# Scan layer: the product ring is split per producing engine, and the tensor engine sums in a new order

A Trainium2 kernel in raw Bass, reviewed for correctness before it was run.

## The reference

~~~python
import numpy as np
import jax
import jax.numpy as jnp
def _softmax(x, axis=-1):
    return jax.nn.softmax(x, axis=axis)
def _gelu(x):
    return jax.nn.gelu(x, approximate=True)
def _silu(x):
    return jax.nn.silu(x)
def _sigmoid(x):
    return jax.nn.sigmoid(x)
def _layernorm(x, axis=-1, eps=1e-5):
    m = jnp.mean(x, axis=axis, keepdims=True)
    v = jnp.var(x, axis=axis, keepdims=True)
    return (x - m) / jnp.sqrt(v + eps)
def _scatter_add(tgt, idx, src, axis=0):
    return tgt.at[idx].add(src)
def _segment_sum(src, seg, n):
    return jax.ops.segment_sum(src, seg, n)
kernel_name = 'mk_conv_preact_d2_conv_nchw384_ac6828'
def setup_inputs(seed: int = 0):
    np.random.seed(seed)
    _w = jnp.asarray
    def _rec_inputs():
        import jax
        import jax.numpy as jnp
        _gk = jax.random.key(seed)
        x = -0.0001538 + 1 * jax.random.normal(jax.random.fold_in(_gk, 1), (4, 384, 64, 64), jnp.float32)
        return x
    x = _rec_inputs()
    def _L0_conv_setup():
        import jax, jax.numpy as jnp
        import numpy as np
        DIM = 384
        D_STATE = 16
        D_CONV = 4
        EXPAND = 2
        D_INNER = EXPAND * DIM
        DT_RANK = DIM // 16
        B_SZ, H_SP, W_SP = (4, 64, 64)
        def _silu(v):
            return v * jax.nn.sigmoid(v)
        key = jax.random.key(seed)
        ks = jax.random.split(key, 12)
        s = lambda k, shape, scale: jax.random.normal(k, shape, dtype=jnp.float32) * scale
        x = jax.random.normal(ks[0], (B_SZ, DIM, H_SP, W_SP), dtype=jnp.float32)
        inputs = {'x': x, 'ln_w': jnp.ones((DIM,), jnp.float32), 'ln_b': jnp.zeros((DIM,), jnp.float32), 'in_proj_w': s(ks[1], (2 * D_INNER, DIM), DIM ** (-0.5)), 'conv_w': s(ks[2], (D_INNER, 1, D_CONV), D_CONV ** (-0.5)), 'conv_b': s(ks[3], (D_INNER,), 0.02), 'x_proj_w': s(ks[4], (DT_RANK + 2 * D_STATE, D_INNER), D_INNER ** (-0.5)), 'dt_w': s(ks[5], (D_INNER, DT_RANK), DT_RANK ** (-0.5)), 'dt_b': s(ks[6], (D_INNER,), 0.5) - 4.0, 'A_log': jnp.log(jnp.broadcast_to(jnp.arange(1, D_STATE + 1, dtype=jnp.float32), (D_INNER, D_STATE))), 'D': jnp.ones((D_INNER,), jnp.float32), 'out_proj_w': s(ks[7], (DIM, D_INNER), D_INNER ** (-0.5))}
        return inputs
    _L0_conv_all = _L0_conv_setup()
    _L0_conv_in = {k: v for k, v in _L0_conv_all.items() if k in ('ln_w', 'ln_b', 'in_proj_w', 'conv_w', 'conv_b', 'x_proj_w', 'dt_w', 'dt_b', 'A_log', 'D', 'out_proj_w', )}
    del _L0_conv_all
    def _L1_conv_setup():
        import jax, jax.numpy as jnp
        import numpy as np
        NUM_HEADS = 8
        CHUNK = 64
        key = jax.random.key(seed)
        k1, k2, k3, k4 = jax.random.split(key, 4)
        B, C, H, W = (16, 384, 64, 64)
        x = jax.random.normal(k1, (B, C, H, W), dtype=jnp.float32)
        qkv_w = jax.random.normal(k2, (3 * C, C), dtype=jnp.float32) * C ** (-0.5)
        proj_w = jax.random.normal(k3, (C, C), dtype=jnp.float32) * C ** (-0.5)
        proj_b = jax.random.normal(k4, (C,), dtype=jnp.float32) * 0.02
        return {'x': x, 'qkv_w': qkv_w, 'proj_w': proj_w, 'proj_b': proj_b}
    _L1_conv_all = _L1_conv_setup()
    _L1_conv_in = {k: v for k, v in _L1_conv_all.items() if k in ('qkv_w', 'proj_w', 'proj_b', )}
    del _L1_conv_all
    return {
        "x": x,
        "L0_conv_ln_w": _L0_conv_in["ln_w"],
        "L0_conv_ln_b": _L0_conv_in["ln_b"],
        "L0_conv_in_proj_w": _L0_conv_in["in_proj_w"],
        "L0_conv_conv_w": _L0_conv_in["conv_w"],
        "L0_conv_conv_b": _L0_conv_in["conv_b"],
        "L0_conv_x_proj_w": _L0_conv_in["x_proj_w"],
        "L0_conv_dt_w": _L0_conv_in["dt_w"],
        "L0_conv_dt_b": _L0_conv_in["dt_b"],
        "L0_conv_A_log": _L0_conv_in["A_log"],
        "L0_conv_D": _L0_conv_in["D"],
        "L0_conv_out_proj_w": _L0_conv_in["out_proj_w"],
        "L1_conv_qkv_w": _L1_conv_in["qkv_w"],
        "L1_conv_proj_w": _L1_conv_in["proj_w"],
        "L1_conv_proj_b": _L1_conv_in["proj_b"],
    }
def reference(x, L0_conv_ln_w, L0_conv_ln_b, L0_conv_in_proj_w, L0_conv_conv_w, L0_conv_conv_b, L0_conv_x_proj_w, L0_conv_dt_w, L0_conv_dt_b, L0_conv_A_log, L0_conv_D, L0_conv_out_proj_w, L1_conv_qkv_w, L1_conv_proj_w, L1_conv_proj_b):
    import jax
    import jax.numpy as jnp
    def _L0_conv_ref(x, ln_w, ln_b, in_proj_w, conv_w, conv_b, x_proj_w, dt_w, dt_b, A_log, D, out_proj_w):
        import jax, jax.numpy as jnp
        import numpy as np
        DIM = 384
        D_STATE = 16
        D_CONV = 4
        EXPAND = 2
        D_INNER = EXPAND * DIM
        DT_RANK = DIM // 16
        B_SZ, H_SP, W_SP = (4, 64, 64)
        def _silu(v):
            return v * jax.nn.sigmoid(v)
        B, C, H, W = x.shape
        L = H * W
        xs = x.reshape(B, C, L).transpose(0, 2, 1)
        mu = jnp.mean(xs, axis=-1, keepdims=True)
        var = jnp.mean((xs - mu) ** 2, axis=-1, keepdims=True)
        xn = (xs - mu) * jax.lax.rsqrt(var + 1e-05) * ln_w + ln_b
        xz = jnp.einsum('blc,dc->bld', xn, in_proj_w)
        xb, z = jnp.split(xz, 2, axis=-1)
        xb_t = xb.transpose(0, 2, 1)
        xc = jax.lax.conv_general_dilated(xb_t, conv_w, window_strides=(1,), padding=[(D_CONV - 1, 0)], feature_group_count=D_INNER, dimension_numbers=('NCH', 'OIH', 'NCH'))
        xc = _silu(xc + conv_b[None, :, None]).transpose(0, 2, 1)
        x_dbl = jnp.einsum('bld,ed->ble', xc, x_proj_w)
        dt = x_dbl[..., :DT_RANK]
        Bm = x_dbl[..., DT_RANK:DT_RANK + D_STATE]
        Cm = x_dbl[..., DT_RANK + D_STATE:]
        dt = jax.nn.softplus(jnp.einsum('blr,dr->bld', dt, dt_w) + dt_b)
        A = -jnp.exp(A_log)
        def step(h, inp):
            dt_t, B_t, C_t, x_t = inp
            dA = jnp.exp(dt_t[:, :, None] * A[None])
            dBx = (dt_t * x_t)[:, :, None] * B_t[:, None, :]
            h = dA * h + dBx
            y_t = jnp.einsum('bdn,bn->bd', h, C_t)
            return (h, y_t)
        h0 = jnp.zeros((B, D_INNER, D_STATE), xc.dtype)
        seq = (jnp.moveaxis(dt, 1, 0), jnp.moveaxis(Bm, 1, 0), jnp.moveaxis(Cm, 1, 0), jnp.moveaxis(xc, 1, 0))
        _, ys = jax.lax.scan(step, h0, seq)
        y = jnp.moveaxis(ys, 0, 1) + xc * D
        y = y * _silu(z)
        out = jnp.einsum('bld,cd->blc', y, out_proj_w)
        return out.transpose(0, 2, 1).reshape(B, C, H, W)
    def _L1_conv_ref(x, qkv_w, proj_w, proj_b):
        import jax, jax.numpy as jnp
        import numpy as np
        NUM_HEADS = 8
        CHUNK = 64
        B, C, H, W = x.shape
        N = H * W
        nh = NUM_HEADS
        hd = C // nh
        scale = hd ** (-0.5)
        nc = N // CHUNK
        t = x.reshape(B, C, N).transpose(0, 2, 1)
        qkv = t @ qkv_w.T
        qkv = qkv.reshape(B, N, 3, nh, hd).transpose(2, 0, 3, 1, 4)
        q, k, v = (qkv[0], qkv[1], qkv[2])
        q = q.reshape(B, nh, nc, CHUNK, hd)
        k = k.reshape(B, nh, nc, CHUNK, hd)
        v = v.reshape(B, nh, nc, CHUNK, hd)
        scores = jnp.einsum('bhnqd,bhnkd->bhnqk', q, k) * scale
        attn = jax.nn.softmax(scores, axis=-1)
        out = jnp.einsum('bhnqk,bhnkd->bhnqd', attn, v)
        out = out.reshape(B, nh, N, hd).transpose(0, 2, 1, 3).reshape(B, N, C)
        out = out @ proj_w.T + proj_b
        return out.transpose(0, 2, 1).reshape(B, C, H, W)
    def _gn(v, G=32, eps=1e-5):
        B_, C_, H_, W_ = v.shape
        g = v.reshape(B_, G, C_ // G, H_, W_)
        m = jnp.mean(g, axis=(2, 3, 4), keepdims=True)
        s = jnp.var(g, axis=(2, 3, 4), keepdims=True)
        return ((g - m) / jnp.sqrt(s + eps)).reshape(v.shape)
    def _ln_c(v, eps=1e-6):
        m = jnp.mean(v, axis=1, keepdims=True)
        s = jnp.var(v, axis=1, keepdims=True)
        return (v - m) / jnp.sqrt(s + eps)
    def _ln_t(v, eps=1e-5):
        m = jnp.mean(v, axis=-1, keepdims=True)
        s = jnp.var(v, axis=-1, keepdims=True)
        return (v - m) / jnp.sqrt(s + eps)
    def _to_tokens(v):
        B_, C_, H_, W_ = v.shape
        return v.reshape(B_, C_, H_ * W_).transpose(0, 2, 1)
    def _from_tokens(t, like):
        B_, C_, H_, W_ = like.shape
        return t.transpose(0, 2, 1).reshape(B_, C_, H_, W_)
    x = x + _L0_conv_ref(_gn(x), L0_conv_ln_w, L0_conv_ln_b, L0_conv_in_proj_w, L0_conv_conv_w, L0_conv_conv_b, L0_conv_x_proj_w, L0_conv_dt_w, L0_conv_dt_b, L0_conv_A_log, L0_conv_D, L0_conv_out_proj_w)
    x = x + _L1_conv_ref(_gn(x), L1_conv_qkv_w, L1_conv_proj_w, L1_conv_proj_b)
    return x
_drawn_inputs = setup_inputs
def setup_inputs(seed=0):
    import zlib
    import numpy as np
    out = dict(_drawn_inputs(seed))
    spreads = {'L0_conv_ln_w': (1.0, 0.2), 'L0_conv_ln_b': (0.0, 0.1), 'L0_conv_D': (1.0, 0.6)}
    factors = {'L0_conv_conv_b': 6.926,
     'L0_conv_dt_b': 26.768,
     'L1_conv_proj_b': 27.816,
     'L0_conv_x_proj_w': 8.0,
     'L0_conv_dt_w': 8.0,
     'L0_conv_A_log': 8.0,
     'L1_conv_qkv_w': 8.0,
     'L1_conv_proj_w': 8.0}
    for name, (base, spread) in spreads.items():
        noise = np.random.default_rng([zlib.crc32(name.encode()), seed]).standard_normal(out[name].shape)
        drawn = base * np.exp(spread * noise) if base else spread * noise
        out[name] = jnp.asarray(drawn.astype(out[name].dtype))
    for name, factor in factors.items():
        out[name] = (out[name] * factor).astype(out[name].dtype)
    return out
~~~

## The kernel before

This version passed the check below.

Parts that the change does not touch are left out, as marked.

~~~python
from contextlib import ExitStack
import numpy as np
import concourse.bass as bass
from concourse import mybir
F32 = mybir.dt.float32
ALU = mybir.AluOpType
ACT = mybir.ActivationFunctionType
AX = mybir.AxisListType
P = 128
NBATCH, DIM, L = 4, 384, 4096
NJ = DIM // P
CH = 512
CPB = L // CH
NCH = NBATCH * CPB
DIN = 2 * DIM
ND = DIN // P
NS = 16
RANK = DIM // 16
NT = CH // P
HALO = 3
GROUP_PARTS = 4
HEADS, HD, WIN = 8, DIM // 8, 64
HP = 64
NU = HEADS // 2
BY_POOL = (2, 5, 8, 11)
BY_DVE = tuple(n for n in range(NS) if n not in BY_POOL)
NDV, NPL = len(BY_DVE), len(BY_POOL)
RH = 4
RC = 8
MEAN_AT, CENTRE_AT, OUT_AT, VAR_AT, NORM_AT = 5, 7, 7, NS + 4, NS + 9
IN_AT, IN_STEP = 2 * NS - 4, 3
CONV_AT = IN_AT + 4
X_AT = IN_AT + 12 * IN_STEP + 7
EXP_LN = "natural_log_exp_and_others"
C_SCAN, C_HCV, C_HCF, C_DBX, C_EXP, C_U, C_RES, C_JIT, C_ONE = 4, 4, RC, NS, NS, 1, NJ, 12, 1
C_ATT = 8
def build(nc, x, ln_w, ln_b, w_in, conv_w, conv_b, w_x, w_dt, dt_b, a_log, d_skip, w_out,
          w_q, w_k, w_v, w_p, proj_b, out):
    xc_d = nc.dram_tensor("xc_spill", (NCH + 1, P, ND, CH), F32).ap()
    z_d = nc.dram_tensor("z_spill", (NCH + 1, P, ND, CH), F32).ap()
    bc_d = nc.dram_tensor("bc_spill", (NCH + 1, 2 * NS, CH), F32).ap()
    x1_d = nc.dram_tensor("x1", (NCH + 1, P, NJ, CH), F32).ap()
    with ExitStack() as ctx:
        ident = ctx.enter_context(nc.sbuf_tensor("ident", [P, P], F32))
        quarter = ctx.enter_context(nc.sbuf_tensor("quarter", [P, P], F32))
        mean_w = ctx.enter_context(nc.sbuf_tensor("mean_w", [P, P], F32))
        eps_col = ctx.enter_context(nc.sbuf_tensor("eps_col", [P, 1], F32))
        stats = ctx.enter_context(nc.sbuf_tensor("stats", [P, (NCH + 1) * NJ * 6], F32))
        gsc = ctx.enter_context(nc.sbuf_tensor("gsc", [P, NCH], F32))
        gbi = ctx.enter_context(nc.sbuf_tensor("gbi", [P, NCH], F32))
        input_statistics(nc, x, ident, quarter, mean_w, eps_col, stats)
        group_affine(nc, "in", stats, quarter, eps_col, gsc, gbi)
        scan_layer(nc, x, ln_w, ln_b, w_in, conv_w, conv_b, w_x, w_dt, dt_b, a_log, d_skip, w_out,
                   xc_d, z_d, bc_d, x1_d, ident, mean_w, eps_col, stats, gsc, gbi)
        group_affine(nc, "mid", stats, quarter, eps_col, gsc, gbi)
        attention_layer(nc, x1_d, w_q, w_k, w_v, w_p, proj_b, out, ident, gsc, gbi)
def input_statistics(nc, x, ident, quarter, mean_w, eps_col, stats):
    RX = 4
    with ExitStack() as ctx:
        xt = ctx.enter_context(nc.sbuf_tensor("st_x", [P, RX, NJ, CH], F32))
        loaded = [ctx.enter_context(nc.semaphore(f"st_loaded{r}")) for r in range(RX)]
        done = ctx.enter_context(nc.semaphore("st_done"))
        made = ctx.enter_context(nc.semaphore("st_made"))
# ... lines 64 to 71 left out
        def _(dve):
            dve.sem_inc(done, RX * NJ)
            nc.vector.memset(stats[:, 0:NJ * 6], 0.0)
            nc.vector.memset(eps_col[:], 1e-5)
            nc.vector.memset(mean_w[:], 1.0 / DIM)
            with dve.Fori(0, NCH // RX) as g:
                for r in range(RX):
                    dve.wait_ge(loaded[r], g * 16 + 16)
                    for j in range(NJ):
                        at = (g * RX + (r + 1)) * (NJ * 6) + j * 6
                        nc.vector.bn_stats(stats[:, bass.ds(at, 6)], xt[:, r, j, :]).then_inc(done, 1)
        @block.gpsimd
        def _(pool):
            nc.gpsimd.memset(ident[:], 0.0).then_inc(made, 1)
            nc.gpsimd.memset(quarter[:], 1.0 / GROUP_PARTS).then_inc(made, 1)
            pool.wait_ge(made, 2)
            nc.gpsimd.affine_select(out=ident[:], in_=ident[:], compare_op=ALU.not_equal, fill=1.0,
                                    base=0, pattern=[[-1, P]], channel_multiplier=1).then_inc(made, 1)
            v = quarter[:].rearrange("p (g k) -> p g k", k=GROUP_PARTS)
            nc.gpsimd.affine_select(out=v, in_=v, compare_op=ALU.is_ge, fill=0.0, base=0,
                                    pattern=[[-GROUP_PARTS, P // GROUP_PARTS], [0, GROUP_PARTS]],
                                    channel_multiplier=1).then_inc(made, 1)
            pool.wait_ge(made, 4)
            nc.gpsimd.affine_select(out=v, in_=v, compare_op=ALU.is_ge, fill=0.0, base=GROUP_PARTS - 1,
                                    pattern=[[GROUP_PARTS, P // GROUP_PARTS], [0, GROUP_PARTS]],
                                    channel_multiplier=-1).then_inc(made, 1)
            pool.wait_ge(made, 5)
def group_affine(nc, tag, stats, quarter, eps_col, gsc, gbi):
    with ExitStack() as ctx:
        mv = ctx.enter_context(nc.sbuf_tensor(f"{tag}_mv", [P, NBATCH, 2], F32))
        dev = ctx.enter_context(nc.sbuf_tensor(f"{tag}_dev", [P, NBATCH], F32))
        sq = ctx.enter_context(nc.sbuf_tensor(f"{tag}_sq", [P, NBATCH], F32))
        mean = ctx.enter_context(nc.sbuf_tensor(f"{tag}_mean", [P, NBATCH], F32))
        rs = ctx.enter_context(nc.sbuf_tensor(f"{tag}_rs", [P, NBATCH], F32))
        bi = ctx.enter_context(nc.sbuf_tensor(f"{tag}_bi", [P, NBATCH], F32))
        pm = ctx.enter_context(nc.psum_tensor(f"{tag}_pm", [P, 512], F32))
        pv = ctx.enter_context(nc.psum_tensor(f"{tag}_pv", [P, 512], F32))
        dv = ctx.enter_context(nc.semaphore(f"{tag}_dv"))
        mm = ctx.enter_context(nc.semaphore(f"{tag}_mm"))
        ac = ctx.enter_context(nc.semaphore(f"{tag}_ac"))
        block = ctx.enter_context(nc.Block())
        @block.vector
        def _(dve):
# ... lines 115 to 122 left out
            dve.wait_ge(dv, 6)
            nc.vector.tensor_tensor(sq[:], dev[:], dev[:], ALU.mult).then_inc(dv, 1)
            dve.wait_ge(dv, 7)
            nc.vector.tensor_tensor(sq[:], sq[:], mv[:, :, 1], ALU.add).then_inc(dv, 1)
            dve.wait_ge(ac, 2)
            nc.vector.scalar_tensor_tensor(out=bi[:], in0=pm[:, 0:NBATCH], scalar=-1.0, in1=rs[:],
                                           op0=ALU.mult, op1=ALU.mult).then_inc(dv, 1)
            dve.wait_ge(dv, 9)
            for dst, src in ((gsc, rs), (gbi, bi)):
                wide = src[:].rearrange("p (b o) -> p b o", o=1).to_broadcast([P, NBATCH, CPB])
                nc.vector.tensor_copy(dst[:].rearrange("p (b c) -> p b c", c=CPB), wide).then_inc(dv, 1)
            dve.wait_ge(dv, 11)
        @block.tensor
        def _(pe):
            pe.wait_ge(dv, 5)
            nc.tensor.matmul(pm[:, 0:NBATCH], quarter[:], mean[:], start=True, stop=True).then_inc(mm, 1)
            pe.wait_ge(dv, 8)
            nc.tensor.matmul(pv[:, 0:NBATCH], quarter[:], sq[:], start=True, stop=True).then_inc(mm, 1)
        @block.scalar
        def _(act):
# ... lines 143 to 148 left out
def scan_layer(nc, x, ln_w, ln_b, w_in, conv_w, conv_b, w_x, w_dt, dt_b, a_log, d_skip, w_out,
               xc_d, z_d, bc_d, x1_d, ident, mean_w, eps_col, stats, gsc, gbi):
    with ExitStack() as ctx:
        def sb(name, shape):
            return ctx.enter_context(nc.sbuf_tensor(name, shape, F32))
        def sem(name):
            return ctx.enter_context(nc.semaphore(name))
# ... lines 156 to 171 left out
        xc = sb("xc", [P, ND, CH])
        zt = sb("zt", [P, 2, CH])
        rstd = zt[:, 0, :]
        squares = [zt[:, 0, :], zt[:, 1, :], xb[:, 0, 0:CH]]
        xd = sb("xd", [64, CH])
        sp_e = sb("sp_e", [P, CH])
        sp_l = sb("sp_l", [P, CH])
        sp_w = sb("sp_w", [P, CH])
        sp_r = sb("sp_r", [P, CH])
        dt = sb("dt", [P, 2, CH])
        u = sb("u", [P, 2, CH])
        xj = sb("xj", [P, 2, CH])
        zj = sb("zj", [P, 2, CH])
        dx = sb("dx", [P, CH])
        bb = sb("bb", [P, NS, CH])
        cc = sb("cc", [P, NS, CH])
        dbx = sb("dbx", [P, RH, CH])
        h = sb("h", [P, RH, CH])
        hc = sb("hc", [P, RC, CH])
        state = sb("state", [P, ND, NS])
        yt_s = sb("yt_s", [P, CH])
        yg = sb("yg", [P, ND, CH])
        def bank(name):
            return ctx.enter_context(nc.psum_tensor(name, [P, 512], F32))
        p_da = [bank("p_da0"), bank("p_da1")]
        p_yt = [bank("p_yt0"), bank("p_yt1")]
        p_yb = bank("p_yb")
        p_dt = bank("p_dt")
        p_g = [bank("p_g0"), bank("p_g1")]
        s_w = sem("weights_loaded")
        s_prep = sem("prepared")
        s_prepa = sem("prepared_act")
        s_prepm = sem("prepared_pe")
        s_exp = sem("exp_done")
        s_scan = sem("scan_done")
        s_hcv = sem("hc_dve")
        s_hcg = sem("hc_pool")
        s_hcf = sem("hc_used")
        s_state = sem("state_kept")
        s_dbx = sem("dbx_done")
        s_u = sem("u_done")
        s_jit = sem("softplus_act")
        s_dt = sem("softplus_dve")
        s_re = sem("softplus_pool")
        s_dtm = sem("dt_mm")
        s_dxu = sem("dx_used")
        s_yts = sem("yt_copied")
        s_yb = sem("yb_done")
        s_gate = sem("gated")
        s_om = sem("out_mm")
        s_res = sem("residual_done")
        s_stat = sem("stats_done")
        s_lna = sem("ln_act")
        s_lnm = sem("ln_mm")
        s_lnd = sem("ln_dve")
        s_im = sem("in_mm")
# ... lines 228 to 243 left out
        N_LOADS = 12
# ... lines 245 to 253 left out
        def _(sp):
# ... lines 255 to 257 left out
            for s in s_zjl:
                sp.sem_inc(s, C_ONE)
            def load_x(q, at):
                sp.wait_ge(s_lnd, q * 6)
# ... lines 262 to 272 left out
            def load_c(q, k):
                src = bc_d[q, NS + 4 * k:NS + 4 * k + 4, :].rearrange("(o n) t -> o n t", o=1).to_broadcast([P, 4, CH])
                sp.dma_start(cc[:, 4 * k:4 * k + 4, :], src).then_inc(s_cl[k], 16)
            def load_xj(i, d):
                m, r = i * ND + d, d % 2
                sp.compute_val(m * 6 - 8 + C_JIT)
                sp.compute_val(m)
                sp.compute_val(i * 16 + 16)
                sp.wait_ge(s_jit, m * 6 - 8 + C_JIT)
                sp.wait_ge(s_u, m)
                if d % 2 == 0:
                    sp.wait_ge(s_xcs[d // 2], i * 16 + 16)
                sp.dma_start(xj[:, r, :], xc_d[i, :, d, :]).then_inc(s_xjl[r], 16)
            def load_zj(i, d):
                m, r = i * ND + d, d % 2
                sp.compute_val(m + C_ONE)
                sp.compute_val(i * 16 + 16)
                sp.wait_ge(s_gate, m + C_ONE)
                if d % 2 == 0:
                    sp.wait_ge(s_zs[d // 2], i * 16 + 16)
# ... lines 293 to 306 left out
            def body(i, kind, b):
# ... lines 308 to 310 left out
                for d in range(ND):
# ... lines 312 to 327 left out
                    if d == 5:
# ... lines 329 to 331 left out
                        for k in range(4):
                            e = i * (ND * NS) + 5 * NS + 4 * k + 4
                            sp.wait_ge(s_dbx, e + C_DBX)
                            load_b(q, k)
                            v = i * (ND * NDV) + 5 * NDV + sum(n < 4 * k + 4 for n in BY_DVE) + C_HCV
                            g = i * (ND * NPL) + 5 * NPL + sum(n < 4 * k + 4 for n in BY_POOL)
                            sp.compute_val(v)
                            sp.compute_val(g)
                            sp.wait_ge(s_hcv, v)
                            sp.wait_ge(s_hcg, g)
                            load_c(q, k)
            chunks(sp, body)
# ... lines 344 to 351 left out
            sp.wait_ge(s_xjl[0], (NCH * 3 + 1) * 16)
            sp.wait_ge(s_zjl[0], (NCH * 3 + 1) * 16 + C_ONE)
        @block.scalar
        def _(act):
            act.sem_inc(s_exp, C_EXP)
            act.sem_inc(s_jit, C_JIT)
            act.sem_inc(s_yts, C_ONE)
            act.preload_act_table_set(EXP_LN)
            act.wait_ge(s_w, 16 * 11)
# ... lines 361 to 410 left out
            def softplus(i, d, step):
# ... lines 412 to 415 left out
                    nc.scalar.activation(sp_e[:], p_dt[:], ACT.Abs, bias=dtb[:, d:d + 1]).then_inc(s_jit, 1)
                elif step == 1:
                    act.wait_ge(s_jit, m * 6 + 1 + C_JIT)
                    nc.scalar.activation(sp_e[:], sp_e[:], ACT.Exp, scale=-1.0).then_inc(s_jit, 1)
                elif step == 2:
                    nc.scalar.activation(sp_r[:], p_dt[:], ACT.Relu, bias=dtb[:, d:d + 1]).then_inc(s_jit, 1)
                elif step == 3:
                    act.wait_ge(s_xjl[r], (i * 3 + d // 2 + 1) * 16)
                    act.wait_ge(s_dxu, m)
                    nc.scalar.activation(dx[:], xj[:, r, :], ACT.Copy, scale=dsk[:, d:d + 1]).then_inc(s_jit, 1)
                elif step == 4:
                    act.wait_ge(s_dt, m * 4 + 1)
                    nc.scalar.activation(sp_l[:], sp_w[:], ACT.Ln).then_inc(s_jit, 1)
                else:
                    act.wait_ge(s_re, m + 1)
                    nc.scalar.activation(sp_e[:], sp_e[:], ACT.Square, scale=0.5 ** 0.5).then_inc(s_jit, 1)
            def copy_y(i, d):
                m = i * ND + d
                act.wait_ge(s_hcf, m * NS + C_HCF)
                act.wait_ge(s_yb, m + C_ONE)
                nc.scalar.activation(yt_s[:], p_yt[(d + 1) % 2][:], ACT.Copy).then_inc(s_yts, 1)
            def prepare(q):
                for j in range(NJ):
                    scale(q, j)
                for j in range(NJ):
                    square(q, j)
                ln_rstd(q)
                exp_rstd(q)
                for k in range(12):
                    copy_in(q, k)
                    if k % 4 == 3:
                        silu(q, k // 4)
                copy_xd(q)
            prepare(0)
            for s in range(6):
                softplus(0, 0, s)
            def body(i, kind, b):
# ... lines 453 to 455 left out
                for d in range(ND):
                    m = i * ND + d
                    for n in range(NS):
                        if n == 0:
                            act.wait_ge(s_dt, m * 4 + 4)
                        act.wait_ge(s_scan, m * NS + n - 1 + C_SCAN)
                        nc.scalar.activation(p_da[n % 2][:], dt[:, d % 2, :], ACT.Exp,
                                             scale=neg_a[:, d, n:n + 1]).then_inc(s_exp, 1)
# ... lines 464 to 490 left out
        def _(dve):
            dve.sem_inc(s_scan, C_SCAN)
            dve.sem_inc(s_hcv, C_HCV)
            dve.sem_inc(s_res, C_RES)
            dve.sem_inc(s_gate, C_ONE)
            dve.sem_inc(s_state, C_ONE)
            nc.vector.memset(p_yt[1][:], 0.0).then_inc(s_prep, 1)
            nc.vector.memset(zj[:, 1, :], 0.0).then_inc(s_prep, 1)
            nc.vector.memset(yg[:], 0.0).then_inc(s_prep, 1)
            nc.vector.memset(halo[:], 0.0).then_inc(s_prep, 1)
            dve.wait_ge(s_w, 16 * 11)
            dve.wait_ge(s_prepa, 1)
            nc.vector.tensor_scalar(neg_a[:], neg_a[:], -1.0, None, ALU.mult).then_inc(s_prep, 1)
            dve.wait_ge(s_prepm, 1)
            for j in range(NJ):
                nc.vector.tensor_scalar(win[:, j, :], win[:, j, :], lnw[:, j:j + 1], None, ALU.mult)\
                    .then_inc(s_prep, 1)
            dve.wait_ge(s_prep, 8)
# ... lines 509 to 512 left out
            def normalise(q, j):
                if j == 0:
                    dve.wait_ge(s_lna, q * 8 + 8)
                    dve.wait_ge(s_os, q * 16)
                nc.vector.tensor_tensor(xn[:, j, :], xs[:, j, :], rstd, ALU.mult).then_inc(s_lnd, 1)
            def conv(q, t, step):
                r = t % 2
# ... lines 520 to 523 left out
                elif step == 1:
# ... lines 525 to 528 left out
                    if t % 2 == 0:
                        dve.wait_ge(s_xcs[t // 2], q * 16)
                    nc.vector.tensor_scalar(xc[:, t, :], xb[:, r, 0:CH], cw[:, t, 0:1], None, ALU.mult)\
                        .then_inc(s_cv, 1)
                elif step < 5:
                    dve.wait_ge(s_cv, base + step)
                    nc.vector.scalar_tensor_tensor(out=xc[:, t, :], in0=xb[:, r, step - 1:step - 1 + CH],
                                                   scalar=cw[:, t, step - 1:step], in1=xc[:, t, :],
                                                   op0=ALU.mult, op1=ALU.add).then_inc(s_cv, 1)
                else:
                    nc.vector.tensor_copy(halo[:, t, :], xb[:, r, CH:CH + HALO]).then_inc(s_cv, 1)
# ... lines 540 to 543 left out
            def softplus(i, d, step):
                m = i * ND + d
                if step == 0:
                    dve.wait_ge(s_jit, m * 6 + 2 + C_JIT)
                    nc.vector.tensor_scalar(sp_w[:], sp_e[:], 1.0, None, ALU.add).then_inc(s_dt, 1)
                elif step == 1:
                    dve.wait_ge(s_jit, m * 6 + 5 + C_JIT)
                    nc.vector.scalar_tensor_tensor(out=sp_w[:], in0=sp_w[:], scalar=1.0, in1=sp_l[:],
                                                   op0=ALU.subtract, op1=ALU.subtract).then_inc(s_dt, 1)
                elif step == 2:
                    dve.wait_ge(s_dt, m * 4 + 2)
                    dve.wait_ge(s_jit, m * 6 + 6 + C_JIT)
                    nc.vector.scalar_tensor_tensor(out=sp_w[:], in0=sp_w[:], scalar=0.0, in1=sp_e[:],
                                                   op0=ALU.max, op1=ALU.min).then_inc(s_dt, 1)
# ... lines 558 to 562 left out
            def gate(i, d):
                m, e, r = i * ND + d, (d - 1) % ND, (d + 1) % 2
                dve.wait_ge(s_yb, m + 1 + C_ONE)
                if d > 0:
                    dve.wait_ge(s_zjl[r], (i * 3 + e // 2 + 1) * 16 + C_ONE)
                else:
                    dve.wait_ge(s_zjl[r], i * (3 * 16) + C_ONE)
                if d == 1:
                    dve.wait_ge(s_om, i * NJ + NJ)
                nc.vector.tensor_tensor(yg[:, e, :], zj[:, r, :], p_yb[:], ALU.mult).then_inc(s_gate, 1)
            def residual(i, j):
                dve.wait_ge(s_om, i * NJ + j + 1)
                if j == 0:
                    dve.wait_ge(s_rl, i * 16 + 16)
                nc.vector.tensor_tensor(xn[:, j, :], xn[:, j, :], p_g[j % 2][:], ALU.add).then_inc(s_res, 1)
            def statistics(i, j):
                dve.wait_ge(s_res, i * NJ + j + 1 + C_RES)
                dve.wait_ge(s_prep, 8)
                nc.vector.bn_stats(stats[:, bass.ds(i * (NJ * 6) + j * 6, 6)], xn[:, j, :]).then_inc(s_stat, 1)
            def scan(i, d, n):
                m, e = i * ND + d, (i * ND + d) * NS + n
                dve.wait_ge(s_exp, e + 1 + C_EXP)
                dve.wait_ge(s_dbx, e + 1 + C_DBX)
                if (n - RH) % NS in BY_DVE:
                    back = BY_DVE.index((n - RH) % NS) + 1 - (NDV if n < RH else 0)
                    dve.wait_ge(s_hcv, m * NDV + back + C_HCV)
                else:
                    dve.wait_ge(s_hcg, m * NPL + BY_POOL.index(n - RH) + 1)
                dve.wait_ge(s_state, m * 4 + n // 4 + C_ONE)
                nc.vector.tensor_tensor_scan(h[:, n % RH, :], p_da[n % 2][:], dbx[:, n % RH, :],
                                             state[:, d, n:n + 1], ALU.mult, ALU.add).then_inc(s_scan, 1)
            def times_c(i, d, n):
                e = (i * ND + d) * NS + n
                dve.wait_ge(s_scan, e + 1 + C_SCAN)
                dve.wait_ge(s_hcf, e + 1)
                if d == 0 and n == min(k for k in BY_DVE if k // 4 == n // 4):
                    dve.wait_ge(s_cl[n // 4], i * 16 + 16)
                nc.vector.tensor_tensor(hc[:, n % RC, :], h[:, n % RH, :], cc[:, n, :], ALU.mult).then_inc(s_hcv, 1)
            def keep_state(i, d, k):
                dve.wait_ge(s_scan, (i * ND + d) * NS + 4 * k + 4 + C_SCAN)
                nc.vector.tensor_copy(state[:, d, 4 * k:4 * k + 4], h[:, :, CH - 1]).then_inc(s_state, 1)
            def prepare(q):
                for j in range(NJ):
                    centre(q, j)
                for j in range(NJ):
                    normalise(q, j)
                for t in range(ND):
                    for s in range(6):
                        conv(q, t, s)
            prepare(0)
            for s in range(4):
                softplus(0, 0, s)
            def body(i, kind, b):
                if kind == "image":
                    dve.wait_ge(s_state, i * (ND * 4) + C_ONE)
                    dve.wait_ge(s_scan, i * (ND * NS) + C_SCAN)
                    nc.vector.memset(state[:], 0.0).then_inc(s_prep, 1)
                    return
                dve.wait_ge(s_prep, b * 2 + 9)
                q = i + 1
                for d in range(ND):
                    for n in range(NS):
                        scan(i, d, n)
                        if n and n - 1 in BY_DVE:
                            times_c(i, d, n - 1)
                        if n % 4 == 3:
# ... lines 629 to 652 left out
            for j in range(NJ):
                residual(NCH, j)
                statistics(NCH, j)
        @block.gpsimd
        def _(pool):
            pool.sem_inc(s_dbx, C_DBX)
            pool.sem_inc(s_u, C_U)
            def relu_e(i, d):
                m = i * ND + d
                pool.wait_ge(s_jit, m * 6 + 3 + C_JIT)
                nc.gpsimd.tensor_tensor(sp_r[:], sp_r[:], sp_e[:], ALU.add).then_inc(s_re, 1)
            def dt_x(i, d):
                m, r = i * ND + d, d % 2
                pool.wait_ge(s_dt, m * 4 + 4)
                pool.wait_ge(s_xjl[r], (i * 3 + d // 2 + 1) * 16)
                pool.wait_ge(s_dbx, m * NS)
                nc.gpsimd.tensor_tensor(u[:, r, :], dt[:, r, :], xj[:, r, :], ALU.mult).then_inc(s_u, 1)
            def times_b(i, d, n):
                m = i * ND + d
                if n == 0:
                    pool.wait_ge(s_u, m + 1 + C_U)
                if d == 0 and n % 4 == 0:
                    pool.wait_ge(s_bl[n // 4], i * 16 + 16)
                pool.wait_ge(s_scan, m * NS + n + 1)
                nc.gpsimd.tensor_tensor(dbx[:, n % RH, :], u[:, d % 2, :], bb[:, n, :], ALU.mult)\
                    .then_inc(s_dbx, 1)
            def times_c(i, d, n):
                e = (i * ND + d) * NS + n
                pool.wait_ge(s_scan, e + 1 + C_SCAN)
                pool.wait_ge(s_hcf, e + 1)
                if d == 0:
                    pool.wait_ge(s_cl[n // 4], i * 16 + 16)
                nc.gpsimd.tensor_tensor(hc[:, n % RC, :], h[:, n % RH, :], cc[:, n, :], ALU.mult)\
                    .then_inc(s_hcg, 1)
            relu_e(0, 0)
            dt_x(0, 0)
            def body(i, kind, b):
                if kind == "image":
                    return
                for d in range(ND):
                    for n in range(NS):
                        times_b(i, d, n)
                        if n - RH in BY_POOL:
                            times_c(i, d, n - RH)
                        if n == 7:
                            if d < ND - 1:
                                relu_e(i, d + 1)
                            else:
                                relu_e(i + 1, 0)
                        if n == 13:
                            if d < ND - 1:
                                dt_x(i, d + 1)
                            else:
                                dt_x(i + 1, 0)
            chunks(pool, body)
        @block.tensor
        def _(pe):
            pe.sem_inc(s_hcf, C_HCF)
            pe.sem_inc(s_yb, C_ONE)
            pe.wait_ge(s_w, 16 * 11)
            for t in range(2 * ND):
                for j in range(NJ):
                    last = nc.tensor.matmul(p_dt[:, t:t + 1], win[:, j, t * P:(t + 1) * P], lnb[:, j:j + 1],
                                            start=j == 0, stop=j == NJ - 1)
            last.then_inc(s_prepm, 1)
            pe.wait_ge(s_prepa, 2)
            pe.wait_ge(s_prep, 8)
            def mean(q):
                pe.wait_ge(s_lna, q * 8 + 3)
                pe.wait_ge(s_xd, q)
                for j in range(NJ):
                    last = nc.tensor.matmul(p_g[1][:], mean_w[:], xs[:, j, :], start=j == 0, stop=j == NJ - 1)
                last.then_inc(s_lnm, 1)
            def variance(q):
                pe.wait_ge(s_lna, q * 8 + 6)
                pe.wait_ge(s_res, q * NJ + 3)
                for j in range(NJ):
                    last = nc.tensor.matmul(p_g[0][:], mean_w[:], squares[j], start=j == 0, stop=j == NJ - 1)
                last.then_inc(s_lnm, 1)
            def project_in(q, k):
# ... lines 733 to 740 left out
                for j in range(NJ):
                    last = nc.tensor.matmul(p_g[(k + 1) % 2][:], win[:, j, t * P:(t + 1) * P], xn[:, j, :],
                                            start=j == 0, stop=j == NJ - 1)
                last.then_inc(s_im, 1)
            def project_x(q):
                pe.wait_ge(s_si, q * 9 + 8)
                pe.wait_ge(s_iev, q * 12 + 11)
                for t in range(ND):
                    last = nc.tensor.matmul(p_g[1][0:64, :], wx[:, t, :], xc[:, t, :], start=t == 0, stop=t == ND - 1)
                last.then_inc(s_xm, 1)
            def project_dt(i, d):
                m = i * ND + d
                if d == 0:
                    pe.wait_ge(s_xd, i + 1)
                pe.wait_ge(s_jit, m * 6 - 3 + C_JIT)
                nc.tensor.matmul(p_dt[:], wdt[:, d * P:(d + 1) * P], xd[0:RANK, :], start=True, stop=True)\
                    .then_inc(s_dtm, 1)
            def project_out(i, j, prepares=True):
                if j == 0:
                    pe.wait_ge(s_gate, i * ND + 1 + C_ONE)
                    pe.wait_ge(s_iev, i * 12 + 12)
                elif j == 1 and prepares:
                    pe.wait_ge(s_lnd, i * 6 + 9)
                elif j == 1:
                    pe.wait_ge(s_xd, i + 1)
                else:
                    pe.wait_ge(s_res, i * NJ + 1 + C_RES)
                for t in range(ND):
                    last = nc.tensor.matmul(p_g[j % 2][:], wout[:, t, j, :], yg[:, t, :],
                                            start=t == 0, stop=t == ND - 1)
                last.then_inc(s_om, 1)
            def add_skip(i, d):
                m = i * ND + d
                pe.wait_ge(s_jit, m * 6 + 4 + C_JIT)
                pe.wait_ge(s_yts, m + C_ONE)
                for b in range(NT):
                    last = nc.tensor.matmul(p_yt[d % 2][:, b * P:(b + 1) * P], dx[:, b * P:(b + 1) * P], ident[:],
                                            start=b == 0, stop=False, is_transpose=True, skip_group_check=True)
                last.then_inc(s_dxu, 1)
            def add_state(i, d, n):
                m = i * ND + d
                if n in BY_DVE:
                    pe.wait_ge(s_hcv, m * NDV + BY_DVE.index(n) + 1 + C_HCV)
                else:
                    pe.wait_ge(s_hcg, m * NPL + BY_POOL.index(n) + 1)
                for b in range(NT):
                    last = nc.tensor.matmul(p_yt[d % 2][:, b * P:(b + 1) * P], hc[:, n % RC, b * P:(b + 1) * P],
                                            ident[:], start=False, stop=n == NS - 1, is_transpose=True,
                                            skip_group_check=True)
                last.then_inc(s_hcf, 1)
            def turn_back(i, d):
                m = i * ND + d
                pe.wait_ge(s_yts, m + 1 + C_ONE)
                pe.wait_ge(s_gate, m + C_ONE)
                for b in range(NT):
                    last = nc.tensor.matmul(p_yb[:, b * P:(b + 1) * P], yt_s[:, b * P:(b + 1) * P], ident[:],
                                            start=True, stop=True, is_transpose=True)
                last.then_inc(s_yb, 1)
            def prepare(q):
                mean(q)
                variance(q)
                for k in range(12):
                    project_in(q, k)
                project_x(q)
            prepare(0)
            project_dt(0, 0)
            def body(i, kind, b):
                if kind == "image":
                    return
                q = i + 1
                for d in range(ND):
                    add_skip(i, d)
                    for n in range(NS):
                        g = d * NS + n
                        if n == 4:
                            turn_back(i, d)
                        if g in (OUT_AT, OUT_AT + 3, OUT_AT + 6):
                            project_out(i, (g - OUT_AT) // 3)
                        if g == MEAN_AT:
                            mean(q)
                        if g == VAR_AT:
                            variance(q)
                        k = g - IN_AT
                        if k % IN_STEP == 0 and 0 <= k // IN_STEP < 12:
                            project_in(q, k // IN_STEP)
                        if g == X_AT:
                            project_x(q)
                        if n == 1:
                            if d < ND - 1:
                                project_dt(i, d + 1)
                            else:
                                project_dt(q, 0)
                        add_state(i, d, n)
            chunks(pe, body)
            turn_back(NCH, 0)
            for j in range(NJ):
                project_out(NCH, j, prepares=False)
def attention_layer(nc, x1, w_q, w_k, w_v, w_p, proj_b, out, ident, gsc, gbi):
    with ExitStack() as ctx:
        def sb(name, shape):
            return ctx.enter_context(nc.sbuf_tensor(name, shape, F32))
        def sem(name):
            return ctx.enter_context(nc.semaphore(name))
        def bank(name, shape=(P, 512)):
            return ctx.enter_context(nc.psum_tensor(name, list(shape), F32))
        wq = sb("wq", [P, NJ, NU, P])
        wk = sb("wk", [P, NJ, NU, P])
        wv = sb("wv", [P, NJ, DIM])
        wp = sb("wp", [P, NU, NJ, P])
        pb = sb("pb", [P, NJ])
        x1s = sb("x1s", [P, 2, NJ, CH])
# ... lines 852 to 892 left out
        def _(sp):
            for dst, src in ((wq, w_q), (wk, w_k), (wv, w_v), (wp, w_p), (pb, proj_b)):
                sp.dma_start(dst[:], src).then_inc(s_w, 16)
            for s in s_os:
                sp.sem_inc(s, C_ATT)
            for r in range(2):
                sp.dma_start(xn[:, r], x1[r + 1]).then_inc(s_xl[r], 16)
# ... lines 900 to 916 left out
        def _(act):
            act.sem_inc(s_ptc, C_ATT)
            def scale(g, r, loads):
                act.wait_ge(s_xl[r], loads)
# ... lines 921 to 971 left out
        def _(dve):
            for s in (s_pd, s_vcd, s_dv, s_oc):
                dve.sem_inc(s, C_ATT)
            nc.vector.memset(vs[:], 0.0).then_inc(s_zero, 1)
            dve.wait_ge(s_zero, 1)
# ... lines 977 to 994 left out
            def normalise(g, s):
# ... lines 996 to 1002 left out
                inv = ri[:, r].rearrange("p u (a o) -> p (u a) o", o=1).to_broadcast([P, HEADS, WIN])
                nc.vector.tensor_tensor(flat, flat, inv, ALU.mult).then_inc(s_dv, 1)
            def copy_o(g, r, s):
                w = g * NT + s
# ... lines 1007 to 1029 left out
            pairs(dve, body)
        @block.tensor
        def _(pe):
            for s in (s_vm, s_sm, s_om, s_pm):
                pe.sem_inc(s, C_ATT)
            pe.wait_ge(s_w, 16 * 5)
            pe.wait_ge(s_zero, 1)
            def project_qk(g, r, k):
# ... lines 1038 to 1044 left out
                for j in range(NJ):
                    last = nc.tensor.matmul(p_d[k % 2][:], w[:, j, k % NU, :], xn[:, r, j, :],
                                            start=j == 0, stop=j == NJ - 1)
                last.then_inc(s_qk, 1)
            def values(g, r, s):
                w = g * NT + s
                pe.wait_ge(s_vcd, w * 2 + C_ATT)
                for j in range(NJ):
                    last = nc.tensor.matmul(p_v[:, 0:DIM], xn[:, r, j, s * P:(s + 1) * P], wv[:, j, :],
                                            start=j == 0, stop=j == NJ - 1)
                last.then_inc(s_vm, 1)
            def scores(g, r, s):
                w = g * NT + s
                pe.wait_ge(s_qkc, g * 8 + 8)
                pe.wait_ge(s_dv, w * 7 - 3 + C_ATT)
                nc.tensor.matmul(p_s[0][:, 0:1], ident[:], ident[:, 0:1], start=True, stop=True)
                for a in range(2):
                    for uu in range(NU):
# ... lines 1063 to 1126 left out
def kernel(**inputs):
# ... lines 1128 to 1166 left out
    for name, v in laid.items():
        v = np.ascontiguousarray(v)
        arrays[f"in_{name}"] = v
        args[name] = nc.dram_tensor(f"in_{name}", v.shape, mybir.dt.from_np(v.dtype), kind="ExternalInput").ap()
    out = nc.dram_tensor("out_0", (NCH, P, NJ, CH), F32, kind="ExternalOutput").ap()
# ... lines 1172 to 1176 left out
~~~

## The change

The products of state and C come from two engines, the vector engine for twelve state indices and the pool engine for four, and the pool's arrive about four steps later. The change gives each producer its own ring (`hc_v` with six slots, `hc_g` with two) and its own release semaphore. The tensor engine can then take each pool product four steps after its index, following `SUM_ORDER`, instead of stalling on it in index order. The SBUF footprint stays at eight slots, and only the order of the sum changes.

~~~diff
--- before.py
+++ after.py
@@ -24,16 +24,17 @@
 NU = HEADS // 2
 BY_POOL = (2, 5, 8, 11)
 BY_DVE = tuple(n for n in range(NS) if n not in BY_POOL)
 NDV, NPL = len(BY_DVE), len(BY_POOL)
+SUM_ORDER = [[n] * (n in BY_DVE) + [n - 4] * (n - 4 in BY_POOL) for n in range(NS)]
 RH = 4
-RC = 8
+RV, RG = 6, 2
 MEAN_AT, CENTRE_AT, OUT_AT, VAR_AT, NORM_AT = 5, 7, 7, NS + 4, NS + 9
 IN_AT, IN_STEP = 2 * NS - 4, 3
 CONV_AT = IN_AT + 4
 X_AT = IN_AT + 12 * IN_STEP + 7
 EXP_LN = "natural_log_exp_and_others"
-C_SCAN, C_HCV, C_HCF, C_DBX, C_EXP, C_U, C_RES, C_JIT, C_ONE = 4, 4, RC, NS, NS, 1, NJ, 12, 1
+C_SCAN, C_HCV, C_DBX, C_EXP, C_U, C_RES, C_JIT, C_ONE = 4, 4, NS, NS, 1, NJ, 12, 1
 C_ATT = 8
 def build(nc, x, ln_w, ln_b, w_in, conv_w, conv_b, w_x, w_dt, dt_b, a_log, d_skip, w_out,
           w_q, w_k, w_v, w_p, proj_b, out):
     xc_d = nc.dram_tensor("xc_spill", (NCH + 1, P, ND, CH), F32).ap()
@@ -186,9 +187,10 @@
         bb = sb("bb", [P, NS, CH])
         cc = sb("cc", [P, NS, CH])
         dbx = sb("dbx", [P, RH, CH])
         h = sb("h", [P, RH, CH])
-        hc = sb("hc", [P, RC, CH])
+        hc_v = sb("hc_v", [P, RV, CH])
+        hc_g = sb("hc_g", [P, RG, CH])
         state = sb("state", [P, ND, NS])
         yt_s = sb("yt_s", [P, CH])
         yg = sb("yg", [P, ND, CH])
         def bank(name):
@@ -205,9 +207,10 @@
         s_exp = sem("exp_done")
         s_scan = sem("scan_done")
         s_hcv = sem("hc_dve")
         s_hcg = sem("hc_pool")
-        s_hcf = sem("hc_used")
+        s_hvf = sem("hc_dve_used")
+        s_hgf = sem("hc_pool_used")
         s_state = sem("state_kept")
         s_dbx = sem("dbx_done")
         s_u = sem("u_done")
         s_jit = sem("softplus_act")
@@ -430,9 +433,10 @@
                     act.wait_ge(s_re, m + 1)
                     nc.scalar.activation(sp_e[:], sp_e[:], ACT.Square, scale=0.5 ** 0.5).then_inc(s_jit, 1)
             def copy_y(i, d):
                 m = i * ND + d
-                act.wait_ge(s_hcf, m * NS + C_HCF)
+                act.wait_ge(s_hvf, m * NDV + RV)
+                act.wait_ge(s_hgf, m * NPL + RG)
                 act.wait_ge(s_yb, m + C_ONE)
                 nc.scalar.activation(yt_s[:], p_yt[(d + 1) % 2][:], ACT.Copy).then_inc(s_yts, 1)
             def prepare(q):
                 for j in range(NJ):
@@ -591,14 +595,14 @@
                 dve.wait_ge(s_state, m * 4 + n // 4 + C_ONE)
                 nc.vector.tensor_tensor_scan(h[:, n % RH, :], p_da[n % 2][:], dbx[:, n % RH, :],
                                              state[:, d, n:n + 1], ALU.mult, ALU.add).then_inc(s_scan, 1)
             def times_c(i, d, n):
-                e = (i * ND + d) * NS + n
-                dve.wait_ge(s_scan, e + 1 + C_SCAN)
-                dve.wait_ge(s_hcf, e + 1)
+                m, k = i * ND + d, BY_DVE.index(n)
+                dve.wait_ge(s_scan, m * NS + n + 1 + C_SCAN)
+                dve.wait_ge(s_hvf, m * NDV + k + 1)
                 if d == 0 and n == min(k for k in BY_DVE if k // 4 == n // 4):
                     dve.wait_ge(s_cl[n // 4], i * 16 + 16)
-                nc.vector.tensor_tensor(hc[:, n % RC, :], h[:, n % RH, :], cc[:, n, :], ALU.mult).then_inc(s_hcv, 1)
+                nc.vector.tensor_tensor(hc_v[:, k % RV, :], h[:, n % RH, :], cc[:, n, :], ALU.mult).then_inc(s_hcv, 1)
             def keep_state(i, d, k):
                 dve.wait_ge(s_scan, (i * ND + d) * NS + 4 * k + 4 + C_SCAN)
                 nc.vector.tensor_copy(state[:, d, 4 * k:4 * k + 4], h[:, :, CH - 1]).then_inc(s_state, 1)
             def prepare(q):
@@ -676,14 +680,14 @@
                 pool.wait_ge(s_scan, m * NS + n + 1)
                 nc.gpsimd.tensor_tensor(dbx[:, n % RH, :], u[:, d % 2, :], bb[:, n, :], ALU.mult)\
                     .then_inc(s_dbx, 1)
             def times_c(i, d, n):
-                e = (i * ND + d) * NS + n
-                pool.wait_ge(s_scan, e + 1 + C_SCAN)
-                pool.wait_ge(s_hcf, e + 1)
+                m, k = i * ND + d, BY_POOL.index(n)
+                pool.wait_ge(s_scan, m * NS + n + 1 + C_SCAN)
+                pool.wait_ge(s_hgf, m * NPL + k + 1)
                 if d == 0:
                     pool.wait_ge(s_cl[n // 4], i * 16 + 16)
-                nc.gpsimd.tensor_tensor(hc[:, n % RC, :], h[:, n % RH, :], cc[:, n, :], ALU.mult)\
+                nc.gpsimd.tensor_tensor(hc_g[:, k % RG, :], h[:, n % RH, :], cc[:, n, :], ALU.mult)\
                     .then_inc(s_hcg, 1)
             relu_e(0, 0)
             dt_x(0, 0)
             def body(i, kind, b):
@@ -706,9 +710,10 @@
                                 dt_x(i + 1, 0)
             chunks(pool, body)
         @block.tensor
         def _(pe):
-            pe.sem_inc(s_hcf, C_HCF)
+            pe.sem_inc(s_hvf, RV)
+            pe.sem_inc(s_hgf, RG)
             pe.sem_inc(s_yb, C_ONE)
             pe.wait_ge(s_w, 16 * 11)
             for t in range(2 * ND):
                 for j in range(NJ):
@@ -779,16 +784,20 @@
                 last.then_inc(s_dxu, 1)
             def add_state(i, d, n):
                 m = i * ND + d
                 if n in BY_DVE:
-                    pe.wait_ge(s_hcv, m * NDV + BY_DVE.index(n) + 1 + C_HCV)
+                    k = BY_DVE.index(n)
+                    pe.wait_ge(s_hcv, m * NDV + k + 1 + C_HCV)
+                    product, used = hc_v[:, k % RV, :], s_hvf
                 else:
-                    pe.wait_ge(s_hcg, m * NPL + BY_POOL.index(n) + 1)
+                    k = BY_POOL.index(n)
+                    pe.wait_ge(s_hcg, m * NPL + k + 1)
+                    product, used = hc_g[:, k % RG, :], s_hgf
                 for b in range(NT):
-                    last = nc.tensor.matmul(p_yt[d % 2][:, b * P:(b + 1) * P], hc[:, n % RC, b * P:(b + 1) * P],
-                                            ident[:], start=False, stop=n == NS - 1, is_transpose=True,
-                                            skip_group_check=True)
-                last.then_inc(s_hcf, 1)
+                    last = nc.tensor.matmul(p_yt[d % 2][:, b * P:(b + 1) * P], product[:, b * P:(b + 1) * P],
+                                            ident[:], start=False, stop=n == SUM_ORDER[-1][-1],
+                                            is_transpose=True, skip_group_check=True)
+                last.then_inc(used, 1)
             def turn_back(i, d):
                 m = i * ND + d
                 pe.wait_ge(s_yts, m + 1 + C_ONE)
                 pe.wait_ge(s_gate, m + C_ONE)
@@ -829,9 +838,10 @@
                             if d < ND - 1:
                                 project_dt(i, d + 1)
                             else:
                                 project_dt(q, 0)
-                        add_state(i, d, n)
+                        for k in SUM_ORDER[n]:
+                            add_state(i, d, k)
             chunks(pe, body)
             turn_back(NCH, 0)
             for j in range(NJ):
                 project_out(NCH, j, prepares=False)
~~~

## The check

The check is the build for the chip, then a run in the instruction-level simulator with its race detector on. The run must end, and the outputs must be finite and agree with the reference within bounds. The ways it can end:

A. it passes
B. a data race: two accesses to the same memory (SBUF, PSUM or DRAM) that nothing orders, a PSUM bank conflict among them
C. a semaphore race: a wait that different increments can meet, or an increment or clear that is not ordered with a wait and can change what the wait sees
D. deadlock or hang: instructions wait on each other for ever, whether the build finds the cycle, the simulator stops, or the run times out
E. NaN or inf turns up in an output or on the way
F. wrong values: finite, but they differ from the reference by more than the check allows
G. a read of memory that was never written or still holds another tile's data, or an access out of bounds
H. the build refuses the kernel: no space, an operand or instruction that the hardware rules do not allow, or a check of the builder such as low-precision accumulation
I. the chip stops the program with an error

## The review, before the run

**Sum order.** `SUM_ORDER` expands to [0],[1],[],[3],[4],[],[6,2],[7],[],[9,5],[10],[],[12,8],[13],[14],[15,11]. All sixteen indices occur once. The last one added is 11, so `stop=n == SUM_ORDER[-1][-1]` falls on the true last product. `add_skip` still opens the bank with `start=b == 0`, and every product uses `start=False`. Only the fp32 summation order moves.

**Ring `hc_v`.** DVE writes slot `k % RV` and PE reads it.
- NDV = 12 is a multiple of 6, so the slot follows the global index.
- PE preloads 6. `dve.wait_ge(s_hvf, m * NDV + k + 1)` therefore means product k-6 has been read.
- PE takes DVE products in k order, so the count identifies the product.
- The reader waits on `s_hcv` at `m * NDV + k + 1 + C_HCV`, with 4 preloaded. This is safe.

**Ring `hc_g`.** NPL = 4 is a multiple of 2 and the preload is 2, so the wait means product k-2 has been read. Pool writes 2, 5, 8, 11 and PE reads them in that order. This is safe.

**Accumulator hand-over.** `copy_y` needs all sixteen products of m-1.
- It waits `s_hvf >= m*12+6` and `s_hgf >= m*4+2`, which are exactly the totals.
- At m = 0 the preloads satisfy both, as the old single preload did.
- The last trip needs 2310 and 770, and both are reached.
- Each semaphore is incremented by PE alone. Matmuls complete in program order (the Trainium skill, "PSUM — Partial Sum Buffer"), so no foreign increment can meet a wait.

**Deadlock, the place that deserves the least trust.** The two-slot pool ring shortens how far DVE can lead PE.
- `times_c(8)` on pool now needs product 2 read at PE step 6, and `scan(12)` needs `times_c(8)`.
- `times_c(11)` needs product 5 read at step 9, and `scan(15)` needs `times_c(11)`.
- `times_c(2)` and `times_c(5)` of the next m need steps 12 and 15 of this one.
- Each of these steps precedes what it releases, so the ring alone has no cycle.

An extra PE operation could close a cycle if it waited for DVE or ACT work beyond that frontier. By the rings alone, with PE held at steps 3–6, DVE reaches step 11. Held at steps 7–9, by the rings alone it reaches step 14.
- `turn_back` at 4 needs `copy_y(m)`, which waits only for the previous m on PE, and the previous gate.
- `mean` at 5 needs ACT's scaling. `centre` starts at DVE step 7 and waits for `mean`, so the scaling already has to come within ACT's reach there.
- `variance` at d=1 step 4 needs the third residual and the squares. Both must precede `normalise` at step 25, and the frontier is 27.
- `project_out(0)` at step 7 needs `gate(i, 0)` by DVE step 14. Its position is in omitted lines. The gate needs `turn_back` at step 4, so a middle step is likely.
- `project_out(1)` needs `centre` from step 7, and `project_out(2)` needs the first residual. With PE held there, the rings alone let DVE reach step 2 or 5 of the next d.
- `project_in` is spaced by three, and by the rings alone at least six steps of lead remain for the copy two projections earlier. `project_x` at d=4 step 7 leaves DVE up to step 14.

**Lost transitive ordering.** DVE's writes to `xc`, `xn` and `yg` that PE reads are still ordered through `s_yb`, `s_om` and `s_lna`. `h` reuse still waits on `s_hcv`/`s_hcg`. `cc` reloads use those two as well.

**Build.**
- The constant tuple has eight names and eight values.
- The SBUF size is unchanged, and there is one more semaphore.
- The generator's `k` in the `min(...)` test has its own scope. In PE's body, `k` is reassigned before its next use.
- `product[:, b * P:(b + 1) * P]` slices a plain two-dimensional view.
- A leftover use of `s_hcf`, `hc` or `RC` in omitted lines would break the build. Every visible use is converted.

**Reads and numerics.** Each ring slot is written before PE reads it, and `p_yt[1]` keeps its memset.

Chances: A 88%, B 2%, C 1%, D 5%, E 0.5%, F 1%, G 0.5%, H 1.5%, I 0.5%.

Forecast: A

## The result

The version passed the check.

## Why

The run ended and its values were accepted, which settles two risks for the simulated run: that the new sum order loses a product, and that the smaller rings stall. The lines show why.

**Why the old ring could not stay as it was.** In the earlier version one counter, `s_hcf`, meant "the first e products have been read". That held only because PE read in index order. PE now reads 0, 1, 3, 4, 6, 2, 7 and so on. With the old shared ring, DVE's product 10 would go to slot 2 after three reads of the trip. Those three are now 0, 1 and 3, so product 2 would still be unread (not run). After the change each counter covers one producer, and PE reads each producer's products in ascending `k`. A count again names a product.

**Slots.** `dve.wait_ge(s_hvf, m * NDV + k + 1)` with 6 preloaded means the product six earlier has been read, and `hc_v[:, k % RV, :]` is its slot. This needs RV to divide 12, because `k` restarts with each `m`. On the pool side RG = 2 divides 4. RG = 3 would have put product 2 of the next trip in slot 0, where product 11 could still be waiting. Indexing with `n % RV` would have used slots 0, 1, 3, 4 and 0 again, so product 6 could overwrite product 0 with its wait already met (neither run).

**Hand-over of the sum.** `copy_y` now waits for `m * NDV + RV` and `m * NPL + RG`, the full totals of all earlier trips. The wait on `s_hgf` is the one that cannot be dropped. The last read of a trip is product 11, from the pool ring, so a wait on `s_hvf` alone could let ACT read the bank before the last addition (not run). Because PE's matmuls complete in program order, the count in `s_hgf` already implies the one in `s_hvf` at this point. `stop=n == SUM_ORDER[-1][-1]` marks that same product, where the old `NS - 1` would have marked 15, one product too early.

**Progress.** PE reads product 2 at step 6, after product 6. Product 6 comes from DVE step 7, after `scan(7)`, which needs no pool product later than 2. `times_c(8)` on the pool then has its slot, and `scan(12)` can go on. Product 5 at step 9 likewise frees product 11 for `scan(15)`. For these two, DVE can be six steps ahead of the PE read it depends on. The next trip's `scan(6)` and `scan(9)` need steps 12 and 15 of this one, a distance of ten. In the earlier version, product 8 needed only product 0 read, so through that product `scan(12)` stood twelve steps from a PE read. DVE's own `times_c(10)`, which comes before `scan(12)`, needed product 2 read at step 2, ten steps away. The margin has therefore shrunk.

**What stays the same.** `cc` reloads and `h` reuse wait on `s_hcv` and `s_hcg`, whose counts and order are untouched. All sixteen indices occur once in `SUM_ORDER`, so only fp32 rounding can move.

**What is not settled.** The positions of `gate`, `residual`, `copy_in` and `copy_y` lie in omitted lines. The pass shows that no cycle arose with them, but not how many steps were spare. It also shows neither the size of the numerical difference nor whether the new order saves time.

## On a chip

No chip run is shown. A chip run would have to confirm that fp32 transposes with `start=False` really add in PSUM, which both versions rely on, and that PE completes its products in issue order, which the Trainium skill's page "TensorE: Matmul & The Clock Gate" states and one counter per ring rests on. Whether the reordering removes PE stalls is also open, since nothing shown measures time.

## The review in hindsight

The forecast was right. The deciding step was to expand `SUM_ORDER` into its sixteen entries and then read each release counter as "the product `k`-6" or "`k`-2 has been read", which holds only because PE takes each producer's products in `k` order. Matching `copy_y` against both totals closed another way to a race.

The deadlock part put numbers on how far DVE gets while PE is held, which suits a change that shortens this lead. It has a real gap: it treats PE held at steps 3 to 9, at the two later `project_out` calls and, with one bound, at `project_in`, but not at `add_skip` and `project_dt`, which wait at steps 0 and 1. By the rings alone, DVE would stop at step 10 with PE held before step 0, because `times_c(9)` needs product 0 read. Another chain stops it sooner: after `times_b(7)` the pool runs `relu_e` for the next index, which waits for ACT's softplus of `p_dt`, and `project_dt` writes that `p_dt` at PE step 1. Until then the pool does not reach `times_b(8)`, so DVE cannot pass `scan(8)`.

The line on lost transitive ordering names the semaphores that, it says, still order `xc`, `xn` and `yg`, without quoting the waits.

## What to carry to other kernels

When a consumer's order changes, check every counter that stood for "the first e items are done", because it names an item only while items are consumed in counting order. When a ring is split by producer, check that each size divides that producer's items per trip if the slot index restarts with each trip, that the preload equals the size, and that any wait for the complete sum covers both counters. Then recount how far each producer can run ahead, using the step at which the consumer now frees a slot, and compare that with every other wait on the consumer.
